# A change to a kernel

A Trainium2 kernel in raw Bass. Each change is traced through the code before it is run; then its result is given, and at the end why.

## The inputs

From the reference program:

~~~python
kernel_name = 'mk_prb_d1_jaxref_r8_b3a478'
_drawn_inputs = setup_inputs
def setup_inputs(seed: int=0):
    np.random.seed(seed)
    _w = jnp.asarray
    def _L0_attn_setup():
        import jax, jax.numpy as jnp
        import numpy as np
        B, N, D_MODEL, H, D_HEAD = (1, 256, 128, 16, 64)
        A0, A1, LIM = (1.0, 1.0, 1.0)
        def _fastmax_causal_p1(q, k, v):
            qn = jnp.max(jnp.linalg.norm(q, axis=-1), axis=-1)[..., None, None]
            kn = jnp.max(jnp.linalg.norm(k, axis=-1), axis=-1)[..., None, None]
            q = LIM * q / qn
            k = LIM * k / kn
            n = q.shape[2]
            kv = jnp.cumsum(k[..., :, None] * v[..., None, :], axis=2)
            num = A0 * jnp.cumsum(v, axis=2) + A1 * jnp.einsum('bhnd,bhnde->bhne', q, kv)
            ksum = jnp.cumsum(k, axis=2)
            den = A0 * jnp.arange(1, n + 1, dtype=q.dtype) + A1 * jnp.einsum('bhnd,bhnd->bhn', q, ksum)
            return num / den[..., None]
        key = jax.random.key(seed)
        ks = jax.random.split(key, 6)
        s = 1.0 / np.sqrt(D_MODEL).astype(np.float32)
        return {'X': jax.random.normal(ks[0], (B, N, D_MODEL), jnp.float32), 'Wq': jax.random.normal(ks[1], (H * D_HEAD, D_MODEL), jnp.float32) * s, 'Wk': jax.random.normal(ks[2], (H * D_HEAD, D_MODEL), jnp.float32) * s, 'Wv': jax.random.normal(ks[3], (H * D_HEAD, D_MODEL), jnp.float32) * s, 'Wo': jax.random.normal(ks[4], (D_MODEL, H * D_HEAD), jnp.float32) * s, 'bo': jnp.zeros((D_MODEL,), jnp.float32)}
    _L0_attn_in = _L0_attn_setup()
    def _L0_ffn_setup():
        import jax, jax.numpy as jnp
        import numpy as np
        NUM_EXPERTS = 8
        TOP_K = 2
        B, T, D, F = (4, 256, 128, 352)
        key = jax.random.key(seed)
        ks = jax.random.split(key, 5)
        return {'x': jax.random.normal(ks[0], (B, T, D), dtype=jnp.float32), 'router_w': jax.random.normal(ks[1], (D, NUM_EXPERTS), dtype=jnp.float32) * 0.02, 'gate_proj': jax.random.normal(ks[2], (NUM_EXPERTS, D, F), dtype=jnp.float32) * 0.02, 'up_proj': jax.random.normal(ks[3], (NUM_EXPERTS, D, F), dtype=jnp.float32) * 0.02, 'down_proj': jax.random.normal(ks[4], (NUM_EXPERTS, F, D), dtype=jnp.float32) * 0.02}
    _L0_ffn_in = _L0_ffn_setup()
    _d = {'L0_attn_X': _L0_attn_in['X'], 'L0_attn_Wq': _L0_attn_in['Wq'], 'L0_attn_Wk': _L0_attn_in['Wk'], 'L0_attn_Wv': _L0_attn_in['Wv'], 'L0_attn_Wo': _L0_attn_in['Wo'], 'L0_attn_bo': _L0_attn_in['bo'], 'L0_ffn_router_w': _L0_ffn_in['router_w'], 'L0_ffn_gate_proj': _L0_ffn_in['gate_proj'], 'L0_ffn_up_proj': _L0_ffn_in['up_proj'], 'L0_ffn_down_proj': _L0_ffn_in['down_proj']}
    _x0 = _d['L0_attn_X']
    _d['L0_attn_X'] = jax.random.normal(jax.random.fold_in(jax.random.key(seed), 1), (8, 1024, 128), dtype=_x0.dtype)
    del _x0
    return _d
def setup_inputs(seed=0):
    import zlib
    import numpy as np
    out = dict(_drawn_inputs(seed))
    spreads = {'L0_attn_bo': (0.0, 0.42)}
    factors = {'L0_ffn_router_w': 8.0,
     'L0_ffn_gate_proj': 8.0,
     'L0_ffn_up_proj': 8.0,
     'L0_ffn_down_proj': 8.0,
     'L0_attn_Wq': 8.0,
     'L0_attn_Wk': 8.0}
    for name, (base, spread) in spreads.items():
        noise = np.random.default_rng([zlib.crc32(name.encode()), seed]).standard_normal(out[name].shape)
        drawn = base * np.exp(spread * noise) if base else spread * noise
        out[name] = jnp.asarray(drawn.astype(out[name].dtype))
    for name, factor in factors.items():
        out[name] = (out[name] * factor).astype(out[name].dtype)
    return out
~~~

## The kernel

This version passes the check below. Parts that the changes do not touch are left out, as marked.

~~~python
import numpy as np
import concourse.bass as bass
from concourse import mybir
from contextlib import ExitStack
B, N, D = 8, 1024, 128
H, DH = 16, 64
E, F = 8, 352
P = 128
C = B * N // P
CB = N // P
HP = H // 2
NCP = CB // 2
SUB = 2 * CB
V1 = DH + 1
K2 = 2
TILES = K2 * C + E
TAIL = 10
CAP = B * N + P
# ... lines 19 to 26 left out
XR = 2 * CB
NB = 8
EPS = 1e-5
def build(nc, x, wkq, wv, wo, bo, rw, gate_up_w, down_head, down_tail, out):
# ... lines 31 to 34 left out
    ys_d = nc.dram_tensor("expert_rows", (K2 * B * N + SPARE * P, D), f32, kind="Internal").ap()
    ctx = ExitStack()
    with ctx:
# ... lines 38 to 46 left out
        xa = place("xa", [P, C, D])
# ... lines 48 to 51 left out
        before, ones = place("before", [P, P], bf16, 2), place("ones", [P, P], bf16, 2)
# ... lines 53 to 56 left out
        slot, meta = place("slot", [P, XR, K2], i32), place("meta", [P, C, K2, 2])
# ... lines 58 to 83 left out
        VC = place("VC", [P, 2, HP, V1], bf16, 2)
# ... lines 85 to 96 left out
        qs = place("qs", [P, NCP, HP, 2 * P])
        over_v = at[0]
        vaug = place("vaug", [P, 2, 2, HP, V1])
        A_at = at[0]
        A = place("A", [P, 2, 2, HP, DH])
        kn = place("kn", [P, 2, HP, DH])
        st_at = at[0]
        st = place("st", [P, 4, HP, V1])
# ... lines 105 to 148 left out
        bank = [ctx.enter_context(nc.psum_tensor(f"bank{n}", [P, 512], f32)) for n in range(NB)]
# ... lines 150 to 161 left out
        a_x, a_l, a_f, a_n, a_vc, a_c, a_r, a_KT, a_S, a_D, a_I, a_N, a_V, a_T, a_O = (
            sem(f"a_{n}") for n in ("x", "l", "f", "n", "vc", "c", "r", "KT", "S", "D", "I", "N", "V", "T", "O"))
        e_xh, e_xs, e_L, e_f, e_sq, e_mx, e_xsr, e_vcf, e_vc, e_R, e_c, e_rk, e_kn, e_A, e_st, e_rd, e_num, e_v, e_nT, e_y = (
            sem(f"e_{n}") for n in ("xh", "xs", "L", "f", "sq", "mx", "xsr", "vcf", "vc", "R", "c", "rk", "kn", "A", "st",
# ... lines 166 to 191 left out
        def halves(n):
            return slice(DH * n, DH * n + DH)
# ... lines 194 to 199 left out
        def uses_fills(G, qk):
            return [("f", G, 4 * qk + g) for g in range(4)]
        def uses_norm(G, qk):
            return [("n", G, qk)]
        def uses_KT(g):
            return [("KT", g, 0), ("KT", g, 1)]
        def uses_S(g):
            return [("S", g, 0), ("S", g, 1)]
        def uses_N(g):
            return [("N", g, hg, par) for hg in range(2) for par in range(2)]
        def uses_D(g):
            return [("D", g, t, hg) for hg in range(2) for t in range(1 if g % CB == CB - 1 else 2)]
        def uses_V(g):
            return [("V", g, 0), ("V", g, 1)]
        def uses_T(g):
            return [("T", g, 0), ("T", g, 1)]
        def psum_order():
            for j in range(2):
                yield from uses_x(j)
            for j in range(NCP):
                yield from uses_fills(j, 0)
                yield from uses_logits(j)
                if j < 2:
                    yield from uses_x(j + 2)
                if j == 2:
                    yield ("VC", 0)
                if j > 0:
                    yield from uses_norm(j - 1, 1)
                yield from uses_fills(j, 1)
                yield from uses_norm(j, 0)
            yield from uses_V(0)
            yield from uses_norm(3, 1)
            yield from uses_V(1)
            yield from uses_KT(0)
            yield ("C", 0)
            yield from uses_S(0)
            yield from uses_D(0)
            yield from uses_KT(1)
            for g in range(C):
                b, c = g // CB, g % CB
                G, more = NCP * (b + 1) + c // 2, b < B - 1
                if c == 0 and g > 0:
                    yield ("O", g - 1)
                yield from uses_N(g)
                if c == CB - 1 and more:
                    yield from uses_norm(G, 0)
                    yield from uses_fills(G, 1)
                    yield from uses_V(g + 2)
                    yield from uses_norm(G, 1)
                    yield ("O", g - 1)
                    yield from uses_T(g)
                    yield ("C", b + 1)
                    yield from uses_D(g + 1)
# ... lines 253 to 272 stand in the diff
                    yield from uses_S(g + 2)
                if c == rank_at(b):
                    yield ("R", b)
# ... lines 276 to 285 stand in the diff
        def pbank(*job):
            return bank[AT[job] % NB]
        def st_no(b, c, t, hg):
            return (4 * CB - 2) * b + 4 * c + 2 * t + hg + 1
        FREED = {
            "x": lambda G: (e_xs, G + 1),
            "l": lambda G: (e_L, G + 1),
            "f": lambda G, f: (e_f, 8 * G + f + 1),
            "n": lambda G, qk: (e_mx, 2 * G + qk + 1),
            "VC": lambda b: (e_vcf, b + 1),
            "C": lambda b: (e_c, b + 1),
            "R": lambda b: (e_rk, b + 1),
            "KT": lambda g, par: (e_kn, 2 * g + par + 1),
            "S": lambda g, par: (e_A, 2 * g + par + 1),
            "D": lambda g, t, hg: (e_st, st_no(g // CB, g % CB, t, hg)),
            "N": lambda g, hg, par: (e_num, 4 * g + 2 * hg + par + 1),
            "V": lambda g, par: (e_v, 2 * g + par + 1),
            "T": lambda g, h: (e_nT, 2 * g + h + 1),
            "O": lambda g: (e_y, g + 1),
        }
        def wait_bank(pe, *job):
            n = AT[job] - NB
            if n >= 0:
                s, v = FREED[JOBS[n][0]](*JOBS[n][1:])
                pe.wait_ge(s, v)
        block = ctx.enter_context(nc.Block())
        @block.sync
        def _(sp):
            sp.dma_start(xa[:, 0:CB, :], x[0]).then_inc(x_in[0], 16)
            sp.dma_start(wraw[:, 0:H * DH], wkq[:, 0:H * DH]).then_inc(w_in[0], 16)
            sp.dma_start(wraw[:, H * DH:2 * H * DH], wkq[:, H * DH:2 * H * DH]).then_inc(w_in[1], 16)
# ... lines 317 to 330 left out
            for k in range(K2):
                for s in range(2):
                    sp.wait_ge(c_out[k][s], 16 * (C // 2))
# ... lines 334 to 349 left out
            with sp.Fori(0, B // OB) as b4:
                for s in range(OB):
                    b = b4 * OB + s
                    sp.wait_ge(o_b, ev(1, b - OB))
                    for k in range(K2):
                        sp.dma_start(er[:, s, k], ys_d[bass.ds((b + B * k) * N, N), :].rearrange("(p c) d -> p c d", p=P)
# ... lines 356 to 359 left out
        def _(pool):
# ... lines 361 to 365 left out
            pool.affine_select(out=ident[:], in_=ident[:], compare_op=ALU.not_equal, fill=1.0,
                               base=0, pattern=[[-1, P]], channel_multiplier=1).then_inc(s_const, 1)
            pool.wait_ge(s_wl, 2)
            for t, v in ((blank[:], 0.0), (psel[:], 0.0), (sel[:], 0.0), (tri[:], 1.0), (before[:], 1.0), (ones[:], 1.0),
                         (onesf[:], 1.0), (first[:], 1.0),
                         (xsr[:], 0.0), (pre[:, 0:1], 0.0), (vaug[:, :, :, :, DH:V1], 1.0), (xn[:, :, D:ROW], 0.0)):
                pool.memset(t, v).then_inc(s_pool, 1)
            pool.wait_ge(s_pool, 13)
            pool.iota(blank[:, :, DST], pattern=[[P, TAIL]], base=K2 * B * N + E * P, channel_multiplier=1,
                      allow_small_or_imprecise_dtypes=True).then_inc(s_blank, 2)
            pool.affine_select(out=tri[:], in_=tri[:], compare_op=ALU.is_ge, fill=0.0,
                               base=0, pattern=[[1, P]], channel_multiplier=-1).then_inc(s_late, 1)
            pool.affine_select(out=before[:], in_=before[:], compare_op=ALU.is_gt, fill=0.0,
# ... lines 379 to 387 left out
            pool.iota(meta[:].rearrange("p (b c) k m -> p b c k m", b=B)[:, :, :, :, 0],
                      pattern=[[N, B], [1, CB], [B * N, K2]], base=0, channel_multiplier=CB,
                      allow_small_or_imprecise_dtypes=True).then_inc(s_late, 1)
            pool.memset(first[:, :, 0:1], 0.0).then_inc(s_late, 1)
            pool.iota(dump[:], pattern=[[P, RT]], base=K2 * B * N, channel_multiplier=1).then_inc(s_late, 1)
            pool.wait_ge(s_late, 9)
            for g in range(4):
                pool.affine_select(out=psel[:], in_=psel[:], compare_op=ALU.not_equal, fill=1.0, base=-32 * g,
                                   pattern=[[-1, 2], [0, DH]], channel_multiplier=1).then_inc(s_late, 1)
                pool.wait_ge(s_late, 10 + g)
            for n in range(6):
                pool.affine_select(out=sel[:], in_=sel[:], compare_op=ALU.not_equal, fill=1.0,
# ... lines 400 to 422 left out
            for b in range(B):
# ... lines 424 to 426 left out
                if b == B - 1:
# ... lines 428 to 430 left out
                    pool.iota(blank2[:, :, DST], pattern=[[P, E]], base=K2 * B * N, channel_multiplier=1,
# ... lines 432 to 447 left out
            pool.wait_ge(a_V, 2 * C)
            pool.memset(dn[:, FT - 1], 0.0).then_inc(f_dz, 1)
            for k in range(K2):
                for s in range(2):
                    pool.wait_ge(c_out[k][s], 16 * (C // 2))
# ... lines 453 to 475 left out
        def _(act):
# ... lines 477 to 488 left out
            def x_hi(G):
                act.wait_ge(a_x, G + 1)
                act.activation(xTh[:, G % NCP].rearrange("p c i -> p (c i)"), pbank("x", G)[:, 0:2 * P], ACT.Copy).then_inc(e_xh, 1)
            def square(G, f):
                group = 2 * G + f // 4
                act.wait_ge(e_f, 8 * G + f + 1)
                if group > 0:
                    act.wait_ge(a_n, group)
                src = ks if f < 4 else qs
                act.activation(sq[:, f % 4], src[:, G % NCP, 2 * (f % 4):2 * (f % 4) + 2, :].rearrange("p h i -> p (h i)"),
                               ACT.Square).then_inc(e_sq, 1)
            def keys_out(g):
                act.wait_ge(a_KT, g + 1)
                for par in range(2):
                    act.activation(kn[:, par].rearrange("p h e -> p (h e)"), pbank("KT", g, par)[:], ACT.Copy).then_inc(e_kn, 1)
            def values_out(g):
                for par in range(2):
                    act.wait_ge(a_V, 2 * g + par + 1)
                    act.activation(vaug[:, g % 2, par, :, 0:DH], pbank("V", g, par)[:].rearrange("p (h e) -> p h e", e=DH),
                                   ACT.Copy).then_inc(e_v, 1)
            def heads_out(g):
                for h in range(2):
                    act.wait_ge(a_T, 2 * g + h + 1)
                    act.activation(numT[:, 4 * h:4 * h + 4, :].rearrange("p h i -> p (h i)"), pbank("T", g, h)[:],
                                   ACT.Copy).then_inc(e_nT, 1)
            def scale_q(b, c):
                act.wait_ge(e_c, b + 1)
                for p in range(4 if c == 0 else 0, HP):
                    q_ = qs[:, c // 2, p, P * (c % 2):P * (c % 2) + P]
                    last = act.activation(q_, q_, ACT.Copy, scale=cvec[:, p:p + 1])
                last.then_inc(e_q, 1)
# ... lines 520 to 542 left out
            for j in range(NCP):
                for f in range(4):
                    square(j, f)
                if j < 2:
                    x_hi(j + 2)
                if j == 2:
                    batch_root(1)
                    normalise(CB)
                    normalise(CB + 1)
                for f in range(4, 8):
                    square(j, f)
            values_out(0)
            scale_root(0)
            values_out(1)
            keys_out(0)
            scale_q(0, 0)
            scale_q(0, 1)
            keys_out(1)
            scale_q(0, 2)
            for g in range(C):
                b, c = g // CB, g % CB
                G, more = NCP * (b + 1) + c // 2, b < B - 1
                if c > 0:
                    heads_out(g - 1)
                if c == CB - 1 and more:
                    if b < B - 2:
                        normalise(CB * (b + 2))
                        normalise(CB * (b + 2) + 1)
                    for f in range(4, 8):
                        square(G, f)
                    values_out(g + 2)
                    scale_root(b + 1)
                    heads_out(g)
                    scale_q(b + 1, 0)
                    keys_out(g + 2)
# ... lines 578 to 594 stand in the diff
                    batch_root(b + 2)
                if c == 5 and b == B - 2:
                    act.preload_act_table(ACT.Sqrt)
                if c in (1, 3, 4) and more:
                    n = c + 1 if c < 4 else c + 2
# ... lines 600 to 606 stand in the diff
                        act.wait_ge(f_w, 16)
                        act.wait_ge(a_N, 2 * (g - 1) + 2)
                        act.wait_ge(f_te, 1)
                    for e in range(4 * (c - 6), 4 * (c - 6) + 4):
                        act.activation(guh[:, e], gu[:, e], ACT.Copy).then_inc(f_wh, 1)
            heads_out(C - 1)
            act.preload_act_table(ACT.Silu)
            def tile_hi(i, s):
                act.wait_ge(f_xT, ev(1, i))
                act.wait_ge(f_u, ev(1, i - 2))
                act.activation(xtTh[:, s, :], bank[0][:, 0:P], ACT.Copy).then_inc(f_xTh, 1)
            def result(i, r, s, uses):
                act.wait_ge(f_y, ev(1, i))
                act.wait_ge(f_sc[r], 16 * uses)
                act.activation(yt[:, r, :], bank[6 + s][:, 0:D], ACT.Copy, scale=wd[:, r, 1:2]).then_inc(f_yt, 1)
            tile_hi(0, 0)
            with act.Fori(0, TILES // RT) as i4:
                for r in range(RT):
                    i, s = i4 * RT + r, r % 2
                    tile_hi(i + 1, 1 - s)
                    act.wait_ge(f_g, ev(1, i))
                    act.wait_ge(f_act, ev(1, i - 2))
                    act.activation(sl[:, s, :], bank[1 + s][:, 0:F], ACT.Silu).then_inc(f_sl, 1)
                    result(i - 2, (r - 2) % RT, s, i4 + 1)
            result(TILES - 2, RT - 2, 0, TILES // RT + 1)
            result(TILES - 1, RT - 1, 1, TILES // RT + 1)
            barrier(act, 1)
            with act.Fori(0, B // OB) as b4:
                for s in range(OB):
                    b = b4 * OB + s
# ... lines 637 to 639 left out
        def _(dve):
# ... lines 641 to 673 left out
            def x_lo(G):
                dve.wait_ge(e_xh, G + 1)
                src = pbank("x", G)
# ... lines 677 to 681 left out
            def copy_fill(G, f):
                dve.wait_ge(a_f, 8 * G + f + 1)
                dst = ks if f < 4 else qs
                dve.tensor_copy(dst[:, G % NCP, 2 * (f % 4):2 * (f % 4) + 2, :].rearrange("p h i -> p (h i)"),
                                pbank("f", G, f)[:]).then_inc(e_f, 1)
            def logits_out(G):
                j = G % NCP
                dve.wait_ge(a_l, G + 1)
                dve.tensor_copy(L[:, G // NCP % 2, 2 * j:2 * j + 2, :].rearrange("p c e -> p (c e)"), pbank("l", G)[:, 0:2 * E]).then_inc(e_L, 1)
            def norm_max(G, qk):
                dve.wait_ge(a_n, 2 * G + qk + 1)
                dve.tensor_reduce(mx[:, G % NCP, qk, :], pbank("n", G, qk)[:].rearrange("p (l i) -> p l i", l=2),
# ... lines 694 to 698 left out
            def values_parts(b):
                dve.wait_ge(a_vc, b + 1)
                src = pbank("VC", b)[:].rearrange("p (h e) -> p h e", e=DH)
                part = VC[:, b % 2, :, 0:DH]
                yf, sf = yv[:].rearrange("p h e -> p (h e)"), pbank("VC", b)[:]
# ... lines 704 to 720 left out
            def scale_out(b):
# ... lines 722 to 724 left out
                dve.tensor_copy(cvec[:], pbank("C", b)[:, 0:HP]).then_inc(e_c, 1)
                dve.wait_ge(e_c, b + 1)
                q_ = qs[:, 0, 0:4, 0:P]
                dve.tensor_tensor(q_, q_, cvec[:, 0:4].unsqueeze(2).broadcast_to([P, 4, P]), ALU.mult).then_inc(e_q0, 1)
            def mask(g):
                dve.wait_ge(a_S, g + 1)
                for par in range(2):
                    dve.scalar_tensor_tensor(A[:, g % 2, par], pbank("S", g, par)[:].rearrange("p (h i) -> p h i", i=DH), 1.0,
                                             causal[:].unsqueeze(1).broadcast_to([P, HP, DH]), ALU.add, ALU.mult).then_inc(e_A, 1)
            def heads(g):
                for hg in range(2):
                    dve.wait_ge(a_N, 2 * g + hg + 1)
                    for par in range(2):
                        v = pbank("N", g, hg, par)[:, 0:4 * V1].rearrange("p (h e) -> p h e", e=V1)
                        dve.reciprocal(rden[:, hg, par], v[:, :, DH]).then_inc(e_rd, 1)
                    for par in range(2):
                        v = pbank("N", g, hg, par)[:, 0:4 * V1].rearrange("p (h e) -> p h e", e=V1)
                        dve.wait_ge(e_rd, 4 * g + 2 * hg + par + 1)
                        if par == 0:
                            dve.tensor_tensor(num[:, 4 * hg:4 * hg + 4, 0, :], v[:, :, 0:DH],
                                              rden[:, hg, 0].unsqueeze(2).broadcast_to([P, 4, DH]), ALU.mult).then_inc(e_num, 1)
                            continue
                        for t in range(2):
                            last = dve.tensor_tensor(num[halves(t), 4 * hg:4 * hg + 4, 1, :], v[halves(1 - t), :, 0:DH],
                                                     rden[halves(1 - t), hg, 1].unsqueeze(2).broadcast_to([DH, 4, DH]), ALU.mult)
                            last.then_inc(e_num if t == 1 else e_n1, 1)
            def state(g):
                b, c = g // CB, g % CB
                for t in range(1 if c == CB - 1 else 2):
                    for hg in range(2):
                        s, hs = 2 * c + t, slice(4 * hg, 4 * hg + 4)
                        dve.wait_ge(a_D, 2 * g + hg + 1)
                        d = pbank("D", g, t, hg)[:, 0:4 * V1]
                        new = st[:, (s + 1) % 4, hs, :].rearrange("p h e -> p (h e)")
                        if s == 0:
                            dve.wait_ge(z_tail, 16)
                            for r in range(RT):
                                dve.wait_ge(f_sc[r], 16 * landed(r))
                            dve.tensor_copy(new, d).then_inc(e_st, 1)
                        else:
                            if t == 1:
                                dve.wait_ge(e_st, st_no(b, c, 0, hg))
                            dve.tensor_tensor(new, d, st[:, s % 4, hs, :].rearrange("p h e -> p (h e)"), ALU.add).then_inc(e_st, 1)
            def attended(g):
                dve.wait_ge(a_O, g + 1)
                dve.tensor_tensor(xa[:, g, :], pbank("O", g)[:, 0:D], xa[:, g, :], ALU.add).then_inc(e_y, 1)
# ... lines 771 to 805 left out
            def place_rows(b):
                dve.wait_ge(a_r, b + 1)
                cs = slice(b * CB, (b + 1) * CB)
                src = pbank("R", b)
# ... lines 810 to 871 left out
            for j in range(NCP):
# ... lines 873 to 887 left out
                if j == 1:
                    for c in range(CB, 2 * CB):
                        chunk_stats(c)
                    batch_stats(1)
                for f in range(4, 8):
                    copy_fill(j, f)
                norm_max(j, 0)
                if j == 2:
                    dve.wait_ge(s_late, 9)
                    dve.wait_ge(s_const, 15)
                    for n in range(2):
                        links[0] += 1
                        dve.tensor_copy(causal[halves(n), :], tri[halves(n), halves(n)]).then_inc(s_chain, 1)
                    links[0] += 1
                    dve.tensor_scalar(cntf[DH:P, 0:1], cntf[DH:P, 0:1], -float(DH * DH), None, ALU.add).then_inc(s_chain, 1)
                    links[0] += 1
                    dve.tensor_scalar(cntf[:, 1:2], negf[:, 0:1], 1.0, None, ALU.add).then_inc(s_chain, 1)
                    dve.wait_ge(s_chain, links[0])
                    link(dve.tensor_tensor(cntf[:, 0:1], cntf[:, 0:1], cntf[:, 1:2], ALU.mult))
                    for n in range(2):
                        links[0] += 1
                        dve.tensor_copy(VC[:, n, :, DH], cntf[:, 0:1].broadcast_to([P, HP])).then_inc(s_chain, 1)
                    dve.wait_ge(s_chain, links[0])
                    values_parts(0)
                    batch_scale(1)
            norm_max(3, 1)
            scale_of(0)
            scale_out(0)
            mask(0)
            state(0)
# ... lines 918 to 924 stand in the diff
                    for f in range(4, 8):
                        copy_fill(G, f)
                    norm_max(G, 0)
                    norm_max(G, 1)
                    scale_of(b + 1)
                    attended(g - 1)
                    scale_out(b + 1)
                    state(g + 1)
                    mask(g + 1)
                    continue
                if c in (0, 2, 4) and more:
                    x_lo(G)
# ... lines 937 to 944 stand in the diff
                    values_parts(b + 1)
                if c == 0 and not more:
                    choose_first(b)
                    choose_second()
                if c == 0:
                    mask(g + 1)
                if c < CB - 2:
                    mask(g + 2)
                if c == rank_at(b):
                    place_rows(b)
                if c == 0:
                    add_bias(b)
                if b < B - 2 and c < 4:
                    chunk_stats((b + 2) * CB + 2 * c)
                    chunk_stats((b + 2) * CB + 2 * c + 1)
                if b < B - 2 and c == 4:
                    batch_stats(b + 2)
                if b < B - 2 and c == 6:
                    batch_scale(b + 2)
                if more:
                    if c > 0:
                        norm_max(G - 1 + c % 2, 1 - c % 2)
                    for f in range(4):
                        copy_fill(G, 4 * (c % 2) + f)
                    if c % 2 == 0:
                        logits_out(G)
                    if c == 1:
                        choose_first(b)
                    if c == 2:
                        choose_second()
                if b == B - 1 and c == 2:
                    pads_of()
# ... lines 977 to 987 left out
            attended(C - 1)
# ... lines 989 to 1021 left out
        def _(pe):
# ... lines 1023 to 1029 left out
            def transpose_x(G):
                wait_bank(pe, "x", G)
                pe.wait_ge(n_xn, 2 * G + 2)
                for i in range(2):
                    last = pe.transpose(pbank("x", G)[:, P * i:P * i + P], xn[:, (2 * G + i) % XR, 0:D], ident[:])
                last.then_inc(a_x, 1)
            def fill(G, f):
                j = G % NCP
                wait_bank(pe, "f", G, f)
                if f == 0:
                    pe.wait_ge(e_xs, G + 1)
                if G == 0:
                    pe.wait_ge(s_wl, f // 2 + 1)
                for i in range(2):
                    w = slice(P * (2 * f + i), P * (2 * f + i) + P)
                    last = split3(pbank("f", G, f)[:, 2 * P * i:2 * P * i + 2 * P].rearrange("p (c i) -> p c i", c=2),
                                  Wh[:, w], Wl[:, w], xTh[:, j], xTl[:, j])
                last.then_inc(a_f, 1)
            def logits(G):
# ... lines 1049 to 1052 left out
                for i in range(2):
                    last = split3(pbank("l", G)[:, E * i:E * i + E], xTh[:, j, i], xTl[:, j, i], rwh[:], rwl[:])
                last.then_inc(a_l, 1)
            def norms(G, qk):
                wait_bank(pe, "n", G, qk)
                pe.wait_ge(e_sq, 8 * G + 4 * qk + 4)
                for g in range(4):
                    last = pe.matmul(pbank("n", G, qk)[32 * g:32 * g + 32, :], nsel[:], sq[:, g], start=True, stop=True,
                                     tile_position=(0, 32 * g))
                last.then_inc(a_n, 1)
            def values(g):
                j, i = g // 2 % NCP, g % 2
                for par in range(2):
                    wait_bank(pe, "V", g, par)
                    if g == 0:
                        pe.wait_ge(s_wvl, par + 1)
                    w = slice(512 * par, 512 * par + 512)
                    split3(pbank("V", g, par)[:], xTh[:, j, i], xTl[:, j, i], Wvh[:, w], Wvl[:, w]).then_inc(a_V, 1)
            def sums(b):
# ... lines 1072 to 1075 left out
                for par in range(2):
                    last = pe.matmul(pbank("VC", b)[halves(par), :], xsr[:].rearrange("p a s -> p (a s)"),
                                     wvraw[:, 512 * par:512 * par + 512], start=True, stop=True, tile_position=(0, DH * par))
                last.then_inc(a_vc, 1)
            def spread(b):
                wait_bank(pe, "C", b)
                pe.wait_ge(e_R, b + 1)
                if b == 0:
                    pe.wait_ge(s_late, 19)
                pe.matmul(pbank("C", b)[:, 0:HP], psel[:], R[:].rearrange("p g l -> p (g l)"), start=True, stop=True).then_inc(a_c, 1)
            def rank(b):
                wait_bank(pe, "R", b)
                pe.wait_ge(s_rows, b + 1)
                pe.matmul(pbank("R", b)[:, 0:E], before[:], rowsum[:], start=True, stop=True)
                pe.matmul(pbank("R", b)[:, E:2 * E], ones[:], rowsum[:], start=True, stop=True).then_inc(a_r, 1)
            def tokens(g, t):
                o = P * (g % 2) + DH * t
                return g // 2 % NCP, slice(o, o + DH)
            def keys(g):
                for par in range(2):
                    wait_bank(pe, "KT", g, par)
                pe.wait_ge(e_f, 8 * (g // 2) + 4)
                j, w = g // 2 % NCP, slice(P * (g % 2), P * (g % 2) + P)
                for p in range(HP):
                    for par in range(2):
                        last = pe.transpose(pbank("KT", g, par)[:, DH * p:DH * p + DH], ks[halves(par), j, p, w],
                                            ident[halves(par), halves(par)], tile_position=(DH * par, 0))
                last.then_inc(a_KT, 1)
            def scores(g):
                for par in range(2):
                    wait_bank(pe, "S", g, par)
                if g % CB == 0:
                    pe.wait_ge(e_q0, g // CB + 1)
                pe.wait_ge(e_q, g + 1)
                for p in range(HP):
                    for t in range(2):
                        for par in range(2):
                            j, w = tokens(g, t)
# ... lines 1114 to 1123 stand in the diff
                    if hg == 0:
                        pe.wait_ge(e_vc, b + 1)
                    pe.wait_ge(e_st, st_no(b, c, 0, hg))
                    for t in range(2):
                        for par in range(2):
                            pe.matmul(pbank("N", g, hg, par)[halves(t ^ par), 0:4 * V1], sel[halves(par), 2 * c + t, :],
                                      VC[halves(par), b % 2, 4 * hg:4 * hg + 4, :].rearrange("p h e -> p (h e)"), start=True, stop=False)
                    for i in range(4):
                        for t in range(2):
                            if c == 0 and t == 0:
# ... lines 1134 to 1142 stand in the diff
                    pe.wait_ge(a_I, 2 * g + hg + 1)
                    for i in range(4):
# ... lines 1145 to 1151 stand in the diff
                pe.wait_ge(e_kn, 2 * g + 2)
                pe.wait_ge(e_v, 2 * g + 2)
                ts = range(1 if g % CB == CB - 1 else 2)
                for hg in range(2):
                    for t in ts:
                        wait_bank(pe, "D", g, t, hg)
                    for i in range(4):
                        for t in ts:
                            for par in range(2):
                                r = halves(t)
                                last = pe.matmul(pbank("D", g, t, hg)[halves(par), V1 * i:V1 * i + V1], kn[r, par, 4 * hg + i, :],
                                                 vaug[r, g % 2, par, 4 * hg + i, :], start=True, stop=True)
                    last.then_inc(a_D, 1)
            def turn(g):
                for h in range(2):
                    wait_bank(pe, "T", g, h)
                    pe.wait_ge(e_num, 4 * g + 2 * h + 2)
                    pe.wait_ge(e_n1, 2 * g + h + 1)
                    for i in range(4):
                        last = pe.transpose(pbank("T", g, h)[:, P * i:P * i + P],
                                            num[:, 4 * h + i].rearrange("p a e -> p (a e)"), ident[:])
                    last.then_inc(a_T, 1)
            def project(g):
                wait_bank(pe, "O", g)
                if g == 0:
                    pe.wait_ge(w_in[4], 32)
                pe.wait_ge(e_nT, 2 * g + 2)
                for p in range(HP):
                    last = pe.matmul(pbank("O", g)[:, 0:D], numT[:, p, :], WoT[:, p, :], start=(p == 0), stop=(p == HP - 1))
                last.then_inc(a_O, 1)
            pe.wait_ge(s_const, 15)
            transpose_x(0)
            transpose_x(1)
            for j in range(NCP):
                for f in range(4):
                    fill(j, f)
                logits(j)
                if j < 2:
                    transpose_x(j + 2)
                if j == 2:
                    sums(0)
                if j > 0:
                    norms(j - 1, 1)
                for f in range(4, 8):
                    fill(j, f)
                norms(j, 0)
            values(0)
            norms(3, 1)
            values(1)
            keys(0)
            spread(0)
            scores(0)
            outer(0)
            keys(1)
            for g in range(C):
                b, c = g // CB, g % CB
# ... lines 1208 to 1215 stand in the diff
                    values(g + 2)
                    norms(G, 1)
                    project(g - 1)
                    turn(g)
                    spread(b + 1)
                    outer(g + 1)
# ... lines 1222 to 1241 stand in the diff
                    scores(g + 2)
                if c == rank_at(b):
                    rank(b)
# ... lines 1245 to 1255 stand in the diff
            def load_expert(i, r):
                pe.reg_load(expert_reg[r % 4], tile_e[0:1, bass.ds(i + 2, 1)])
            def tile_expert(r):
                return pe.snap(expert_reg[r % 4], min_val=0, max_val=E - 1)
            def transpose_tile(i, r):
                pe.wait_ge(f_xTl, ev(1, i - 1))
                pe.transpose(bank[0][:, 0:P], xt[:, r, 0:D], ident[:]).then_inc(f_xT, 1)
            def gate_up(i, s, ex, g, free, done):
                pe.wait_ge(free, ev(1, i - 2))
                wh = guh[:, bass.ds(ex, 1), g, :].rearrange("p a f -> p (a f)")
                wl = gul[:, bass.ds(ex, 1), g, :].rearrange("p a f -> p (a f)")
                split3(bank[1 + 2 * g + s][:, 0:F], xtTh[:, s, :], xtTl[:, s, :], wh, wl).then_inc(done, 1)
            def transpose_hidden(i, s):
                pe.wait_ge(f_act, ev(1, i))
                pe.wait_ge(f_aTc, ev(1, i - 1))
                for t in range(FT):
                    last = pe.transpose(bank[5][:, P * t:P * t + P], act_[:, s, P * t:P * t + P], ident[:])
                last.then_inc(f_aT, 1)
            def down_(i, s, ex):
                pe.wait_ge(f_aTc, ev(1, i))
                pe.wait_ge(f_yt, ev(1, i - 2))
                for t in range(FT):
                    last = pe.matmul(bank[6 + s][:, 0:D], aT[:, s, t, :], dn[:, t, bass.ds(ex, 1), :].rearrange("p a f -> p (a f)"),
                                     start=(t == 0), stop=(t == FT - 1))
                last.then_inc(f_y, 1)
            pe.wait_ge(f_xt[0], 16)
            transpose_tile(0, 0)
            pe.wait_ge(f_ms, 3)
            pe.wait_ge(f_te, 1)
            for n in (-2, -1, 0):
# ... lines 1286 to 1321 left out
def kernel(**inputs):
    import concourse.bacc as bacc
    from concourse import mybir as mb
    from concourse.bass_utils import run_bass_kernel_spmd as run
# ... lines 1326 to 1334 left out
    return np.ascontiguousarray(r.results[0]["out_0"].transpose(0, 2, 1, 3)).reshape(B, N, D)
~~~

## The check

Each version is built for the chip and then run in the instruction-level simulator with its race detector on. The run must end, and the outputs must be finite and agree with the reference within bounds. A version can fail by a data race, a semaphore race, a deadlock, NaN or inf, wrong values, a read of memory that it has not written, or a refusal by the build. The simulator fills memory that was never written with NaN and refuses most reads of bytes that still belong to an earlier tile.

## Change 1, to the kernel above

~~~diff
--- before.py
+++ after.py
@@ -253,20 +253,18 @@
                     yield from uses_KT(g + 2)
                     yield from uses_S(g + 1)
                     continue
+                if c > 0:
+                    yield ("O", g - 1)
+                if g + 2 < C:
+                    yield from uses_V(g + 2)
                 if c in (0, 2, 4) and more:
                     yield from uses_x(G)
-                if g + 2 < C:
-                    yield from uses_V(g + 2)
                 if c == 5 and more:
                     yield from uses_x(G + 1)
+                if g + 1 < C:
+                    yield from uses_D(g + 1)
                 if c == 6 and more:
                     yield ("VC", b + 1)
-                if c > 0:
-                    yield ("O", g - 1)
-                if g + 1 < C:
-                    yield from uses_D(g + 1)
-                if g + 2 < C:
-                    yield from uses_KT(g + 2)
                 if c == 0:
                     yield from uses_S(g + 1)
                 if c < CB - 2:
@@ -276,10 +274,16 @@
                 if more:
                     if c > 0:
                         yield from uses_norm(G - 1 + c % 2, 1 - c % 2)
-                    yield from uses_fills(G, c % 2)
+                    yield from uses_fills(G, c % 2)[:2]
+                if g + 2 < C:
+                    yield from uses_KT(g + 2)
+                if more:
+                    yield from uses_fills(G, c % 2)[2:3]
+                yield from uses_T(g)
+                if more:
+                    yield from uses_fills(G, c % 2)[3:]
                     if c % 2 == 0:
                         yield from uses_logits(G)
-                yield from uses_T(g)
             yield ("O", C - 1)
         JOBS = list(psum_order())
         AT = {job: n for n, job in enumerate(JOBS)}
@@ -578,17 +582,15 @@
                     scale_q(b + 1, 1)
                     scale_q(b + 1, 2)
                     continue
+                if g + 2 < C:
+                    values_out(g + 2)
                 if c in (0, 2, 4) and more:
                     x_hi(G)
-                if g + 2 < C:
-                    values_out(g + 2)
                 if c == 5 and more:
                     x_hi(G + 1)
                 if c == rank_at(b):
                     act.wait_ge(s_mm, b + 1)
                     act.activation(mm[:], mm[:], ACT.Exp).then_inc(s_exp, 1)
-                if g + 2 < C:
-                    keys_out(g + 2)
                 if c + 3 < CB:
                     scale_q(b, c + 3)
                 if c == 5 and b < B - 2:
@@ -600,7 +602,12 @@
                     normalise(CB * (b + 1) + n)
                     normalise(CB * (b + 1) + n + 1)
                 if more:
-                    for f in range(4):
+                    for f in range(2):
+                        square(G, 4 * (c % 2) + f)
+                if g + 2 < C:
+                    keys_out(g + 2)
+                if more:
+                    for f in range(2, 4):
                         square(G, 4 * (c % 2) + f)
                 if b == B - 1 and c >= 6:
                     if c == 6:
@@ -918,7 +925,7 @@
             for g in range(C):
                 b, c = g // CB, g % CB
                 G, more = NCP * (b + 1) + c // 2, b < B - 1
-                if c == 0 and g > 0:
+                if g > 0 and c < CB - 1 or b == B - 1:
                     attended(g - 1)
                 heads(g)
                 if c == CB - 1 and more:
@@ -937,8 +944,6 @@
                 if c == 5 and more:
                     x_lo(G + 1)
                     values_before(b + 1)
-                if c > 0:
-                    attended(g - 1)
                 if g + 1 < C:
                     state(g + 1)
                 if c == 6 and more:
@@ -1114,10 +1119,10 @@
                             last = pe.matmul(pbank("S", g, par)[halves(t), DH * p:DH * p + DH], ks[halves(par), j, p, w],
                                              qs[halves(par), j, p, w], start=True, stop=True)
                 last.then_inc(a_S, 1)
-            def heads_from(g):
+            def at_(g, hg, par, t, i):
+                return pbank("N", g, hg, par)[halves(t ^ par), V1 * i:V1 * i + V1]
+            def from_past(g):
                 b, c = g // CB, g % CB
-                def at_(hg, par, t, i):
-                    return pbank("N", g, hg, par)[halves(t ^ par), V1 * i:V1 * i + V1]
                 for hg in range(2):
                     for par in range(2):
                         wait_bank(pe, "N", g, hg, par)
@@ -1134,9 +1139,10 @@
                                 continue
                             for par in range(2):
                                 j, w = tokens(g, t)
-                                last = pe.matmul(at_(hg, par, t, i), qs[halves(par), j, 4 * hg + i, w],
+                                last = pe.matmul(at_(g, hg, par, t, i), qs[halves(par), j, 4 * hg + i, w],
                                                  st[halves(par), (2 * c + t) % 4, 4 * hg + i, :], start=False, stop=False)
                     last.then_inc(a_I, 1)
+            def from_chunk(g):
                 pe.wait_ge(e_A, 2 * g + 2)
                 pe.wait_ge(e_v, 2 * g + 2)
                 for hg in range(2):
@@ -1145,7 +1151,7 @@
                         for t in range(2):
                             for par in range(2):
                                 r = halves(t)
-                                last = pe.matmul(at_(hg, par, t, i), A[r, g % 2, par, 4 * hg + i, :], vaug[r, g % 2, par, 4 * hg + i, :],
+                                last = pe.matmul(at_(g, hg, par, t, i), A[r, g % 2, par, 4 * hg + i, :], vaug[r, g % 2, par, 4 * hg + i, :],
                                                  start=False, stop=(i == 3))
                     last.then_inc(a_N, 1)
             def outer(g):
@@ -1208,8 +1214,9 @@
                 G, more = NCP * (b + 1) + c // 2, b < B - 1
                 if c == 0 and g > 0:
                     project(g - 1)
-                heads_from(g)
+                from_past(g)
                 if c == CB - 1 and more:
+                    from_chunk(g)
                     norms(G, 0)
                     for f in range(4, 8):
                         fill(G, f)
@@ -1222,20 +1229,19 @@
                     keys(g + 2)
                     scores(g + 1)
                     continue
+                if c > 0:
+                    project(g - 1)
+                from_chunk(g)
+                if g + 2 < C:
+                    values(g + 2)
                 if c in (0, 2, 4) and more:
                     transpose_x(G)
-                if g + 2 < C:
-                    values(g + 2)
                 if c == 5 and more:
                     transpose_x(G + 1)
+                if g + 1 < C:
+                    outer(g + 1)
                 if c == 6 and more:
                     sums(b + 1)
-                if c > 0:
-                    project(g - 1)
-                if g + 1 < C:
-                    outer(g + 1)
-                if g + 2 < C:
-                    keys(g + 2)
                 if c == 0:
                     scores(g + 1)
                 if c < CB - 2:
@@ -1245,11 +1251,17 @@
                 if more:
                     if c > 0:
                         norms(G - 1 + c % 2, 1 - c % 2)
-                    for f in range(4):
+                    for f in range(2):
                         fill(G, 4 * (c % 2) + f)
+                if g + 2 < C:
+                    keys(g + 2)
+                if more:
+                    fill(G, 4 * (c % 2) + 2)
+                turn(g)
+                if more:
+                    fill(G, 4 * (c % 2) + 3)
                     if c % 2 == 0:
                         logits(G)
-                turn(g)
             project(C - 1)
             pe.wait_ge(e_y, C)
             expert_reg = [pe.alloc_register(f"expert{n}") for n in range(4)]
~~~

### Trace

1. Hunks in order.
 - psum_order: `("O", g - 1)` moves ahead of V for c > 0. D moves ahead of VC. KT moves between fills 1 and 2, T between fills 2 and 3. Touches the bank map (`AT[job] % NB`, NB = 8).
 - ACT: `values_out` before `x_hi`; `keys_out` after two squares. Touches kn, vaug, sq, xTh.
 - DVE: `attended(g - 1)` moves before `heads(g)` under a new condition; the later call goes. Touches xa, e_y, a_O.
 - PE: `heads_from` is split into `from_past` (a_I) and `from_chunk` (a_N); `at_` takes g.
 - PE loop: `project(g - 1)` sits between the two halves; `keys` and `turn` move among the fills.

2. Does the PE issue order equal the generator's job order? For c = 2 with more, the jobs are N×4, O, V×2, x, D×4, S×2, (R), n, f0, f1, KT×2, f2, T×2, f3, l. PE runs from_past, project, from_chunk, values, transpose_x, outer, scores, (rank), norms, fill 0, fill 1, keys, fill 2, turn, fill 3, logits. These match. At c = 0 the O comes first in both. At c = 6, D precedes VC and `outer` precedes `sums`. At c = 7 with more, `from_past` then `from_chunk` still take the four N banks before norms. `uses_fills` returns a list, so `[:2]`, `[2:3]` and `[3:]` are legal.

3. Can a bank wait close a cycle? Number c = 2 without R: N 0–3, O 4, V 5–6, x 7, D 8–11, S 12–13, n 14, f0 15, f1 16, KT 17–18, f2 19, T 20–21, f3 22, l 23, next N 24–27, next O 28.
 - D 8–11 wait on N 0–3 (e_num). DVE runs `heads(g)` before `state(g + 1)`.
 - S 12 waits on O 4 (e_y): `attended(g - 1)` is DVE's first act in the trip.
 - T 20–21 wait on S 12–13 (e_A): `mask` is issued before DVE reaches the fills.
 - f3 waits on n 14: `norm_max` precedes `copy_fill`.
 - Next N 24–27 wait on f1, KT, KT, f2, all freed in the earlier trip. Next O waits on T0, freed by `heads_out(g)`, the first ACT work of that trip.
 At c = 6: VC 11, n 12, f0 13, f1 14, KT 15–16, f2 17, T 18–19, so T1 waits on VC. `values_parts(b + 1)` on DVE follows `state(g + 1)`, and PE issues `outer` then `sums`. No cycle.

4. Last batch, 17 jobs a trip for c = 1 to 5 apart from R: N 0–3, O 4, V 5–6, D 7–10, S 11–12, KT 13–14, T 15–16. Next N 17–20 wait on D and S, next O 21 on KT, next D 24 on T1 and 25–27 on that trip's N. Their freeing ops come earlier on ACT, or are `heads` and `state`, which precede them on DVE. Closed.

5. Does the new DVE condition call each `attended` once? `g > 0 and c < CB - 1 or b == B - 1`: g = 0 gives none; g = 1 gives chunk 0; g = 7 is false, and the continue branch runs `attended(6)`; g = 8 gives 7; g = 63 has b = 7 and gives 62. The tail adds `attended(C - 1)`. That is 64 increments of e_y in order.

6. Can DVE block in `attended(g - 1)` while PE needs it? `project(g - 1)` follows `from_past(g)`, which waits for e_st of `state(g)` (previous trip), e_vc and N banks. It then needs e_nT = 2(g - 1) + 2, from `heads_out(g - 1)` on ACT, which waits for `turn(g - 1)`. None needs DVE work of trip g, and `from_chunk` stands behind project. Closed.

7. Do the buffers survive the new order?
 - vaug[g % 2]: `values_out(g + 2)` waits on a_V; `values(g + 2)` follows `from_chunk(g)`, and `outer(g)` ran the trip before. Matmuls complete in program order, as the Trainium skill's TensorE page says.
 - A[g % 2]: `mask(g + 2)` waits on a_S, whose scores follow `from_chunk(g)`.
 - kn: `keys_out(g + 2)` waits on a_KT, and `keys(g + 2)` still follows `outer(g + 1)`.
 - st: `state(g + 1)` at t = 1 writes slot 2c mod 4, which `from_past(g)` reads; it waits on a_D, issued after that.
 - num: `heads(g)` waits on a_N, behind `turn(g - 1)`.
 - numT: `heads_out(g)` waits on a_T; `turn(g)` follows `project(g - 1)`.
 - xTh slot 3 at c = 5: `values(7)` reads it, then `transpose_x(G + 1)` raises a_x, which `x_hi` awaits.
 - ks: at c even, fills 0 and 1 overwrite slot c//2, whose scores and keys are done; `keys(g + 2)` reads the next slot. At c = 6 it reads slot 0, filled at c = 0.

8. Does project between the halves disturb open accumulation? N occupies four consecutive jobs and O is either the fifth (c > 0) or the one before, so always another bank. `start=True` clears only its own bank's bits by the PSUM page of the Trainium skill. `from_chunk` adds with start=False onto intact bits. Its loop uses only g, hg, i, t, par, so no name is lost from the split.

9. Same-engine order: `add_bias(b)` runs at c = 0, and presumably touches xa, which `attended` reads at c = 1. Earlier, `heads(g)` stood between, with `dve.wait_ge(e_rd, ...)`. For b < 7, `from_past` at c = 1 waits on e_f of f1 and f2 copied after `add_bias`, so a_O orders it. For b = 7 there are no fills: the project(56) chain runs through masks, e_kn and e_nT, all before `add_bias(7)`. The Trainium skill's VectorE page warns that back-to-back read-after-write on that engine is unsafe without a wait. Whether `add_bias` ends with a wait of its own, as `link` calls seem to, is in lines left out. This stays open.

10. Another reordering: `scores(63)` now precedes `keys(63)`. An unseen overlay of ks guarded only by a_S would be exposed. The printed guards for late weights, `a_N >= 2 * (g - 1) + 2` on ACT after its own `keys_out(63)`, and `a_V` on Pool for dn, do not rest on that order for ks. No printed failure here.

11. Weighing: bank order, counts, buffers and queue order all close on printed lines. The riskiest new access is `attended(56)` reading xa directly behind `add_bias(7)`; its closing line is not printed. If a fault exists it should be a data race there. The printed lines point to a pass.

Verdict before the run: it passes the check (chance of passing: 68 in 100).

### Result

The version passed the check. It also gave the right result on a Trainium2 chip.

## Why change 1 passed

A near version failed with a data race:

~~~text
RaceCondition: Single-core race (core 0)
WRITE(vaug_128) without proper synchronization with prior op READ(vaug_128) which is PE instruction #398, but this WRITE is only synchronized with PE instructions through #394.
Prior Instruction I-8832 :  PE Matmult wait:S[a_I]>=1 out=[dt.float32@bank0_set:[[512, 64], [1, 65]]] in=[dt.float32@vaug_128_set:[[2080, 64], [1, 65]], dt.float32@A_129_set:[[2048, 64], [1, 64]]] start_tensor_calc=False stop_tensor_calc=False tile_size=(64, 64) tile_position=(0, 0) 
[cut]
~~~

From that version to this one (the hunks that bear on the fault; 7 others are left out):

~~~diff
--- before.py
+++ after.py
@@ -1230,7 +1230,9 @@
                     scores(g + 1)
                     continue
+                if c > 0:
+                    project(g - 1)
+                from_chunk(g)
                 if g + 2 < C:
                     values(g + 2)
-                from_chunk(g)
                 if c in (0, 2, 4) and more:
                     transpose_x(G)
~~~

The riskiest point is the vaug slot. `values_out(g + 2)` on ACT writes `vaug[:, g % 2, ...]`, the slot that `from_chunk(g)` on PE still reads as `vaug[r, g % 2, par, ...]`. The only printed wait in `values_out` before that write is `act.wait_ge(a_V, 2 * g + par + 1)`, raised by `values`. So the write is safe only if `from_chunk(g)` comes before `values(g + 2)` on PE. This version has `from_chunk(g)` and then `values(g + 2)`. A skill page states that matmuls start and complete in program order, so a_V also covers those reads. `outer(g)`, the other reader, was issued a trip earlier.

The near version issued `values(g + 2)` first, then `from_chunk(g)`. Its message shows this: the unprotected read is PE #398, a Matmult on `vaug_128` and `A_129` with wait `S[a_I]>=1`. That value is 2 * g + hg + 1 at g = 0, hg = 0, in `from_chunk(0)`. The write is ordered only through #394, an earlier PE instruction, likely the end of a `values(2)` group. The message does not name the writer; `values_out(2)` is likely. In the kernel before the change, `heads_from(g)` as a whole preceded `values(g + 2)`. The near version on a chip: not run.

The trace in hindsight. Step 7 decided it, closing vaug with "`values(g + 2)` follows `from_chunk(g)`".

Step 3, "At c = 6: VC 11 ... T 18–19": false. Chunk g + 1 is the batch's last, so `uses_D` yields two jobs; without R, VC is 9 and T 16–17. T1 still waits on VC.

Step 8, "O is either the fifth (c > 0) or the one before": false at c = CB - 1 with more, where O is the thirteenth job; no project splits the halves there.

Step 4's "next D 24 on T1 and 25–27 on that trip's N" fails when the next trip is c = 6: there g + 2 equals C, so no V is issued, and its two D are 22–23, which wait on the second KT and on T0. Its list of freeing ops also leaves out `mask`, which frees the S banks that next N 19–20 wait on; `mask` runs on DVE in the earlier trip, so the step still closes.

Step 6, "`project(g - 1)` follows `from_past(g)`" and "`from_chunk` stands behind project": the first is false at c = 0, where project comes first, and the second at c = CB - 1 with more, where `from_chunk(g)` precedes project and `attended(g - 1)` is not DVE's first act.

Step 9 rested on the left-out `add_bias`; its doubt brought no race in the simulator and no wrong result on the chip in this run. Step 10's overlay was a guess and did not appear.

To carry over. When a consumer of a double-buffered tile is split or moved on PE, check that it is still issued before the matmul whose semaphore is the only wait of the engine that refills that slot.
